# Transformer block: two half-step feed-forwards with token-generated low-rank terms around attention

A Trainium2 kernel in raw Bass for eight cores, and a series of changes to it. Each change is traced through the code, then its result is given.

For each of two sequences of 2048 tokens the kernel runs a feed-forward `f1`, attention in two halves of four heads, and a feed-forward `f2`, with the residual held in `R`. The tensor engine multiplies into eight PSUM banks, the scalar engine evicts them with Gelu, Exp, copies and scalings, and the vector engine applies the normalisation and adds results into `R`. In each feed-forward, tokens 1 to 16 produce the low-rank factors `o1z`, `E1`, `o2z` and `E2`, and the products `T` and `U` carry the scale column `scol`. Weights pass through three buffers `wb`, filled by DMAs from the GpSimd and Sync queues. `emit` runs twice: the first pass records the count each semaphore reaches at each key, and the second writes those counts into the waits that order the engines.

## The inputs

The reference program's inputs, by name, type and shape, before any split over the cores:

~~~text
L0_attn_x: float32 [16, 2048, 1024]
L0_attn_gamma: float32 [1024]
L0_attn_w_qkv: float32 [3072, 1024]
L0_attn_w_out: float32 [1024, 1024]
L0_ffn_W1: float32 [4096, 1024]
L0_ffn_b1: float32 [4096]
L0_ffn_W2: float32 [1024, 4096]
L0_ffn_b2: float32 [1024]
L0_ffn_scale: float32 []
~~~

## The kernel

This version passes the check below. Parts that the changes do not touch are left out, as marked.

~~~python
import contextlib
import numpy as np
import ml_dtypes
import concourse.bass as bass
import concourse.mybir as mybir
F32 = mybir.dt.float32
BF16 = mybir.dt.bfloat16
AF = mybir.ActivationFunctionType
ALU = mybir.AluOpType
AX = mybir.AxisListType
bfnp = ml_dtypes.bfloat16
DM = 1024
S = 2048
BPC = 2
H = 4096
CC = 8
HC = 32
DH = 128
NHALF = 2
HPH = 4
SCALE_ATTN = DH ** -0.5
CUSH = 30.0
NT = 1024
LN_EPS = 1e-5
KT0, V0, QT0, OA0 = 0, HPH * S, 2 * HPH * S, 3 * HPH * S
NSLAB = 24
SLABW = 4096
# ... lines 28 to 51 left out
class Sig:
    def __init__(self, sem, step, known):
        self.sem, self.step, self.known = sem, step, known
        self.seen, self.n = {}, 0
    def up(self, key):
        self.n += self.step
        self.seen[key] = self.n
        return self.step
    def at(self, key):
        return self.known[key] if self.known is not None else 1
COMPUTE_SIGS = (
# ... lines 63 to 68 left out
DMA_SIGS = ("ini", "b2out", "b2in", "xs0", "xs1", "xs2", "wl0", "wl1", "wl2", "wc0", "wc1", "wc2", "wst0", "wst1", "wst2") + tuple(
    f"xl{i}" for i in range(8)) + tuple(f"st{i}" for i in range(8))
def quads(st, seq, ti):
    out = [(0, 0), (1, 0), (0, 1), (1, 1)]
    if ti == 1 or (st == "f1" and seq > 0):
        out = [(0, 0), (0, 1), (1, 0), (1, 1)]
    return out + [(q, nh) for q in range(2, 8) for nh in range(2)]
def ff_bank(st, seq, ti, n):
    tile = seq * 4 + (0 if st == "f1" else 2) + ti
    return (80 * tile + n) % 6
# ... lines 79 to 94 left out
USES = weight_uses()
USE_NO = {name: n for n, (name, _, _, _) in enumerate(USES)}
PROJ = []
# ... lines 98 to 105 left out
NORMS = [(w, h, nb) for nb in range(4) for w in range(2) for h in range(HPH)]
NORM_AFTER = {0: [30 + (i * 18) // 32 for i in range(32)], 1: [16 + i for i in range(24)] + [40 + i for i in range(8)]}
UNITS = [(h, qb) for h in range(HPH) for qb in range(4)]
# ... lines 109 to 112 left out
        def push(item):
            pending.append(item)
            if len(pending) > 2:
                steps.append(("pv",) + pending.pop(0))
# ... lines 117 to 135 left out
STEPS = attn_steps()
S_BANK = (0, 1, 7)
LAST_G = {ui: gi for what, h, qb, kt, gi, ui in STEPS if what == "pv"}
def emit(tables):
    nc = bass.Bass("TRN2", target_bir_lowering=False)
    C = host_constants()
    xT = nc.dram_tensor("xT", [BPC, CC, 128, S], F32, kind="ExternalInput").ap()
    outT = nc.dram_tensor("outT", [BPC, CC, 128, S], F32, kind="ExternalOutput").ap()
    wall = nc.dram_tensor("wall", [NSLAB, 128, SLABW], F32, kind="ExternalInput").ap()
    b1h = nc.dram_tensor("b1h", [128, HC], F32, kind="ExternalInput").ap()
    b2h = nc.dram_tensor("b2h", [8, 128], F32, kind="ExternalInput").ap()
    gamh = nc.dram_tensor("gamh", [128, CC], F32, kind="ExternalInput").ap()
    scaleh = nc.dram_tensor("scaleh", [1, 1], F32, kind="ExternalInput").ap()
    consts = {k: nc.inline_tensor(v, name=k).ap() for k, v in C.items()}
    wsb = nc.dram_tensor("wsb", [NSLAB, 128, SLABW], BF16, kind="Internal").ap()
    b2scr = nc.dram_tensor("b2scr", [3, DM], BF16, kind="Internal").ap()
    with contextlib.ExitStack() as ctx:
        def sb(name, shape, dtype):
            return ctx.enter_context(nc.sbuf_tensor(name, shape, dtype))
        R = sb("R", [128, CC * S], F32)
        arena = sb("arena", [128, HC * NT], BF16)
        xn = sb("xn", [128, CC * S], BF16)
        wb = [sb(f"wb{i}", [128, SLABW], BF16) for i in range(3)]
# ... lines 159 to 163 left out
        E1 = sb("E1", [128, DM], BF16)
        o1z = sb("o1z", [128, CC * 128], BF16)
        E2 = sb("E2", [128, DM], BF16)
        o2z = sb("o2z", [128, CC * 32], BF16)
        lt = sb("lt", [19, DM], BF16)
        b1c = sb("b1c", [128, HC], F32)
        gamc = sb("gamc", [128, CC], F32)
        scol = sb("scol", [128, 1], F32)
        ident = sb("ident", [128, 128], BF16)
        meanb = sb("meanb", [128, 128], BF16)
# ... lines 174 to 176 left out
        sel = sb("sel", [19, SEL_W], BF16)
        cols = sb("cols", [128, 3], F32)
        nrm = sb("nrm", [128, 32], F32)
        nrx = sb("nrx", [128, 12], F32)
        negm = sb("negm", [128, HPH], F32)
        U = [pb[:, 0:512], pb[:, 512:1024]]
        T = pb[:, 1024:2048]
# ... lines 184 to 186 left out
        ps = [ctx.enter_context(nc.psum_tensor(f"ps{i}", [128, 512], F32)) for i in range(8)]
        p6b = ps[6][:, :].bitcast(BF16)
        g = {}
        for name in COMPUTE_SIGS:
            g[name] = Sig(ctx.enter_context(nc.semaphore(name=name)), 1, tables.get(name))
        for name in DMA_SIGS:
            g[name] = Sig(ctx.enter_context(nc.semaphore(name=name)), 16, tables.get(name))
        def rsl(cc, t0, w=512):
            return R[:, cc * S + t0: cc * S + t0 + w]
        def xsl(cc, t0):
            return xn[:, cc * S + t0: cc * S + t0 + 512]
        def h_act(hc, nh):
            return arena[:, hc * NT + nh * 512: hc * NT + (nh + 1) * 512]
        def r_ready(e, st, seq, n0):
            if st == "f1" and seq == 0:
                name = ("xs0", "xs1", "xs2", "xs2")[n0 // 512]
                e.wait_ge(g[name].sem, g[name].at(7 if name == "xs2" else 3))
            elif st == "f1":
                for cc in range(CC):
                    e.wait_ge(g[f"xl{cc}"].sem, g[f"xl{cc}"].at((seq, n0 // NT)))
            elif st == "at":
                e.wait_ge(g["res"].sem, g["res"].at((seq, "f1", CC - 1, n0)))
            else:
                e.wait_ge(g["resa"].sem, g["resa"].at((seq, 1, CC - 1, n0)))
        def landing(n):
            return g[f"wc{n % 3}" if USES[n][2] else f"wl{n % 3}"]
        def w_ready(e, name):
            n = USE_NO[name]
            loaded = landing(n)
            e.wait_ge(loaded.sem, loaded.at(n))
            return wb[n % 3]
        def tensor_program(pe):
            freed = {}
            def bank_free(b):
                if b in freed:
                    name, key = freed[b]
                    pe.wait_ge(g[name].sem, g[name].at(key))
            def ln(st, seq, n0):
                k = (st, seq, n0)
                bank_free(6)
                pe.wait_ge(g["add"].sem, g["add"].at((k, 6)))
                pe.matmul(ps[6][:, :], meanf[:, :], tB[:, :], start=True, stop=True).then_inc(
                    g["sum_mm"].sem, g["sum_mm"].up(k))
                freed[6] = ("sub", (k, CC - 1))
                yield
                bank_free(7)
                for cc in range(CC):
                    pe.wait_ge(g["sq"].sem, g["sq"].at((k, cc)))
                    pr = cc % 2
                    pe.matmul(ps[7][:, :], meanb[:, :], sqt[:, pr * 512:(pr + 1) * 512], start=(cc == 0),
                              stop=(cc == CC - 1)).then_inc(g["sq_mm"].sem, g["sq_mm"].up((k, cc)))
                    yield
                freed[7] = ("var", k)
            def lora_tokens(st, seq):
                f = (st, seq)
                pe.wait_ge(g["xnd"].sem, g["xnd"].at((st, seq, 0, CC - 1)))
                bank_free(6)
                for cc in range(CC):
                    i = pe.transpose(p6b[0:16, cc * 128:(cc + 1) * 128], xn[:, cc * S + 1: cc * S + 17], ident[:, :])
                i.then_inc(g["tr_mm"].sem, g["tr_mm"].up(f))
                freed[6] = ("lt_ev", f)
                yield
                pe.wait_ge(g["lt_ev"].sem, g["lt_ev"].at(f))
                for half in range(2):
                    b = 6 + half
                    bank_free(b)
                    for c4 in range(4):
                        cc = half * 4 + c4
                        i = pe.matmul(ps[b][:, c4 * 128:(c4 + 1) * 128], lt[0:16, cc * 128:(cc + 1) * 128],
                                      sel[0:16, SEL_O1:SEL_O1 + 128], start=True, stop=True)
                    i.then_inc(g["o1_mm"].sem, g["o1_mm"].up((f, half)))
                    freed[b] = ("o1_ev", (f, half))
                yield
                for half in range(2):
                    b = 6 + half
                    bank_free(b)
                    pe.matmul(ps[b][:, :], sel[0:16, SEL_E1:SEL_E1 + 128], lt[0:16, half * 512:(half + 1) * 512],
                              start=True, stop=True).then_inc(g["e1_mm"].sem, g["e1_mm"].up((f, half)))
                    freed[b] = ("e1_ev", (f, half))
                yield
            def lora_second(st, seq):
                f = (st, seq)
                bank_free(6)
                for qc in range(CC):
                    i = pe.matmul(ps[6][:, qc * 32:(qc + 1) * 32], lt[0:16, qc * 128:(qc + 1) * 128],
                                  sel[0:16, SEL_O2:SEL_O2 + 32], start=True, stop=True)
                i.then_inc(g["o2_mm"].sem, g["o2_mm"].up(f))
                freed[6] = ("o2_ev", f)
                pe.wait_ge(g["b2in"].sem, g["b2in"].at(0))
                for half in range(2):
                    b = 7 - half
                    bank_free(b)
                    for i2 in range(2):
                        i4 = half * 2 + i2
                        for j in range(4):
                            out = ps[b][32 * j:32 * j + 32, i2 * 256:(i2 + 1) * 256]
                            i = pe.matmul(out, sel[0:16, SEL_E2 + 32 * i4: SEL_E2 + 32 * i4 + 32], lt[0:16, j::4],
                                          start=True, stop=(j > 0))
                            if j == 0:
                                i = pe.matmul(out, sel[0:19, SEL_B:SEL_B + 32], lt[0:19, i4 * 256:(i4 + 1) * 256],
                                              start=False, stop=True)
                    i.then_inc(g["e2_mm"].sem, g["e2_mm"].up((f, half)))
                    freed[b] = ("e2_ev", (f, half))
            def t_block(st, seq, n0):
                pe.wait_ge(g["o1_ev"].sem, g["o1_ev"].at(((st, seq), 1)))
                pe.wait_ge(g["xnd"].sem, g["xnd"].at((st, seq, n0, CC - 1)))
                bank_free(7)
                for cc in range(CC):
                    i = pe.matmul(ps[7][:, :], o1z[:, cc * 128:(cc + 1) * 128], xsl(cc, n0), start=(cc == 0),
                                  stop=(cc == CC - 1))
                i.then_inc(g["t_mm"].sem, g["t_mm"].up((st, seq, n0)))
                freed[7] = ("t_ev", (st, seq, n0))
            def front(st, seq):
                yield from ln(st, seq, 0)
                yield from lora_tokens(st, seq)
                t_block(st, seq, 0)
                yield from ln(st, seq, 512)
            def second_phase_side(st, seq, ti):
                if st == "f1" and ti == 0:
                    for n0, idle in ((NT, 4), (NT + 512, 15)):
                        for _ in range(idle):
                            yield
                        yield from ln(st, seq, n0)
                    for _ in range(14):
                        yield
                    t_block(st, seq, NT)
                    yield
                    t_block(st, seq, NT + 512)
                elif st == "f1":
                    for n0, idle in ((0, 4), (512, 15)):
# ... lines 317 to 319 left out
                elif ti == 0:
                    for n0, idle in ((NT, 4), (NT + 512, 15)):
                        for _ in range(idle):
                            yield
                        yield from ln(st, seq, n0)
                    for _ in range(14):
                        yield
                    t_block(st, seq, NT)
                    yield
                    t_block(st, seq, NT + 512)
                elif seq + 1 < BPC:
                    for _ in range(4):
# ... lines 332 to 341 left out
            def ffn(st, seq):
                f = (st, seq)
                for ti in range(2):
                    t0 = ti * NT
                    t_late = ti == 0
                    for n, (q, nh) in enumerate(quads(st, seq, ti)):
# ... lines 348 to 350 left out
                        wt = w_ready(pe, ("w1", st, seq, ti, q))
                        pe.wait_ge(g["xnd"].sem, g["xnd"].at((st, seq, t0 + nh * 512, CC - 1)))
                        pe.wait_ge(g["t_ev"].sem, g["t_ev"].at((st, seq, t0 + nh * 512)))
                        if n == 0 and ti == 0:
                            pe.wait_ge(g["e1_ev"].sem, g["e1_ev"].at((f, 1)))
# ... lines 356 to 371 left out
                    def u_sums(nh):
                        pe.wait_ge(g["o2_ev"].sem, g["o2_ev"].at(f))
                        pe.wait_ge(g["gelu"].sem, g["gelu"].at((f, ti, 7, nh, 3)))
                        bank_free(7)
                        for qc in range(CC):
                            for j in range(4):
                                m = pe.matmul(ps[7][32 * j:32 * j + 32, :], o2z[:, qc * 32:(qc + 1) * 32],
                                              h_act(8 * j + qc, nh), start=(qc == 0), stop=(qc == CC - 1))
                        m.then_inc(g["u_mm"].sem, g["u_mm"].up((f, ti, nh)))
                        freed[7] = ("u_ev", (f, ti, nh))
                    u_sums(0)
                    for n in range(16):
# ... lines 384 to 394 left out
                        if n == 0:
                            pe.wait_ge(g["e2_ev"].sem, g["e2_ev"].at((f, 1)))
                        pe.wait_ge(g["u_ev"].sem, g["u_ev"].at((f, ti, nh)))
                        pe.matmul(ps[b][:, :], E2[:, oc * 128:(oc + 1) * 128], U[nh], start=False, stop=True).then_inc(
                            g["w2_mm"].sem, g["w2_mm"].up((f, ti, oc, nh)))
# ... lines 400 to 404 left out
            def attn(seq):
                for hh in range(NHALF):
                    a = (seq, hh)
                    def norms():
                        for i, (w, h, nb) in enumerate(NORMS):
                            b = 4 + i % 2
                            pe.wait_ge(g["nsq"].sem, g["nsq"].at((a, i)))
                            bank_free(b)
                            pe.matmul(ps[b][:, :], onesb[:, :], sqt[:, (i % 2) * 512:(i % 2 + 1) * 512], start=True,
                                      stop=True).then_inc(g["nrm_mm"].sem, g["nrm_mm"].up((a, i)))
                            freed[b] = ("nmax", (a, i))
                            yield
                    def ln_side():
                        yield
                        yield
                        yield from ln("at", seq, 1024)
                        for _ in range(7):
                            yield
                        yield from ln("at", seq, 1536)
                    lns = ln_side() if hh == 0 else iter(())
                    nrs = norms()
                    for n, (kind, h, nb) in enumerate(PROJ):
                        next(lns, None)
                        wt = w_ready(pe, ("at", seq, hh, "qkv".index(kind)))
                        if hh == 0:
                            pe.wait_ge(g["xnd"].sem, g["xnd"].at(("at", seq, nb * 512, CC - 1)))
                        b = n % 2
                        bank_free(b)
# ... lines 433 to 479 left out
                    wt = w_ready(pe, ("at", seq, hh, 3))
                    side = front("f2", seq) if hh == 1 else iter(())
                    for qb in range(4):
                        pe.wait_ge(g["oaev"].sem, g["oaev"].at((a, 12 + qb)))
# ... lines 484 to 494 left out
                    for _ in side:
                        pass
            pe.wait_ge(g["ini"].sem, g["ini"].at("all"))
            for seq in range(BPC):
                if seq == 0:
# ... lines 500 to 502 left out
                attn(seq)
                ffn("f2", seq)
        def scalar_program(act):
            held = {}
            def free(name):
                for s, k in held.get(name, ()):
                    act.wait_ge(g[s].sem, g[s].at(k))
            def ln(st, seq, n0):
# ... lines 511 to 523 left out
                act.wait_ge(g["var"].sem, g["var"].at(k))
                act.activation(rstd[:, :], tA[:, :], AF.Ln, bias=cols[:, 2:3] if st == "at" else cols[:, 1:2]).then_inc(
                    g["lnv"].sem, g["lnv"].up(k))
                act.wait_ge(g["lnv"].sem, g["lnv"].at(k))
                act.activation(rstd[:, :], rstd[:, :], AF.Exp, scale=-0.5).then_inc(g["rstd"].sem, g["rstd"].up(k))
                held["tA"] = [("xnd", (st, seq, n0, CC - 1))]
                held["rstd"] = [("xnd", (st, seq, n0, CC - 1))]
                yield
            def ln_all(st, seq, n0):
                for _ in ln(st, seq, n0):
                    pass
            def lora_tokens(st, seq):
                f = (st, seq)
                free("lt")
                act.wait_ge(g["tr_mm"].sem, g["tr_mm"].at(f))
                act.copy(lt[0:16, :], p6b[0:16, :]).then_inc(g["lt_ev"].sem, g["lt_ev"].up(f))
                free("o1z")
                for half in range(2):
                    act.wait_ge(g["o1_mm"].sem, g["o1_mm"].at((f, half)))
                    act.copy(o1z[:, half * 512:(half + 1) * 512], ps[6 + half][:, :]).then_inc(
                        g["o1_ev"].sem, g["o1_ev"].up((f, half)))
                for half in range(2):
                    act.wait_ge(g["e1_mm"].sem, g["e1_mm"].at((f, half)))
                    act.copy(E1[:, half * 512:(half + 1) * 512], ps[6 + half][:, :]).then_inc(
                        g["e1_ev"].sem, g["e1_ev"].up((f, half)))
            def lora_second(st, seq):
                f = (st, seq)
                free("E2")
                act.wait_ge(g["o2_mm"].sem, g["o2_mm"].at(f))
                act.copy(o2z[:, :], ps[6][:, 0:256]).then_inc(g["o2_ev"].sem, g["o2_ev"].up(f))
                for half in range(2):
                    act.wait_ge(g["e2_mm"].sem, g["e2_mm"].at((f, half)))
                    act.copy(E2[:, half * 512:(half + 1) * 512], ps[7 - half][:, :]).then_inc(
                        g["e2_ev"].sem, g["e2_ev"].up((f, half)))
                held["lt"] = [("e2_mm", (f, 1))]
            def t_block(st, seq, n0):
                free("T")
                act.wait_ge(g["t_mm"].sem, g["t_mm"].at((st, seq, n0)))
                act.mul(T[:, n0 % NT:n0 % NT + 512], ps[7][:, :], scol[:, 0:1]).then_inc(g["t_ev"].sem, g["t_ev"].up((st, seq, n0)))
            def front(st, seq):
                ln_all(st, seq, 0)
                lora_tokens(st, seq)
                t_block(st, seq, 0)
                ln_all(st, seq, 512)
            def ffn(st, seq):
                f = (st, seq)
                for ti in range(2):
                    t0 = ti * NT
                    t_late = ti == 0
                    for n, (q, nh) in enumerate(quads(st, seq, ti)):
                        if t_late and nh == 1:
                            t_block(st, seq, t0 + 512)
                            t_late = False
                        for i in range(4):
                            hc = q + 8 * i
                            act.wait_ge(g["h_mm"].sem, g["h_mm"].at((f, ti, q, nh, i)))
                            act.activation(h_act(hc, nh), ps[ff_bank(st, seq, ti, 4 * n + i)][:, :], AF.Gelu,
                                           bias=b1c[:, hc:hc + 1]).then_inc(
                                g["gelu"].sem, g["gelu"].up((f, ti, q, nh, i)))
                        if ti == 0 and n == 11:
                            lora_second(st, seq)
                    held["T"] = [("h_mm", (f, ti, 7, 1, 3))]
                    held["o1z"] = [("h_mm", (f, ti, 7, 1, 3))]
                    for nh in range(2):
                        free(f"U{nh}")
                        act.wait_ge(g["u_mm"].sem, g["u_mm"].at((f, ti, nh)))
                        act.activation(U[nh], ps[7][:, :], AF.Identity, scale=scol[:, 0:1], bias=cols[:, 0:1]).then_inc(g["u_ev"].sem, g["u_ev"].up((f, ti, nh)))
                        held[f"U{nh}"] = [("w2_mm", (f, ti, 7, nh))]
                    held["E2"] = [("w2_mm", (f, ti, 7, 1))]
                    if st == "f1" and ti == 1:
                        ln_all("at", seq, 0)
                        ln_all("at", seq, 512)
                    elif ti == 0:
                        ln_all(st, seq, NT)
                        ln_all(st, seq, NT + 512)
                        t_block(st, seq, NT)
                        t_block(st, seq, NT + 512)
                    elif seq + 1 < BPC:
                        ln_all("f1", seq + 1, 0)
# ... lines 603 to 605 left out
            def attn(seq):
                for hh in range(NHALF):
                    a = (seq, hh)
                    def norms():
                        for i, (w, h, nb) in enumerate(NORMS):
                            reg = KT0 if w else QT0
                            act.wait_ge(g["proj_ev"].sem, g["proj_ev"].at((a, PROJ.index(("k" if w else "q", h, nb)))))
                            free(f"sqt{i % 2}")
                            act.activation(sqt[:, (i % 2) * 512:(i % 2 + 1) * 512],
                                           arena[:, reg + h * S + nb * 512: reg + h * S + (nb + 1) * 512],
                                           AF.Square).then_inc(g["nsq"].sem, g["nsq"].up((a, i)))
                            held[f"sqt{i % 2}"] = [("nrm_mm", (a, i))]
                            yield
                    def ln_side():
                        yield from ln("at", seq, 1024)
                        for _ in range(6):
                            yield
                        yield from ln("at", seq, 1536)
                    lns = ln_side() if hh == 0 else iter(())
                    nrs = norms()
                    for n, (kind, h, nb) in enumerate(PROJ):
# ... lines 627 to 629 left out
                        if kind == "q":
                            i = act.mul(arena[:, QT0 + h * S + nb * 512: QT0 + h * S + (nb + 1) * 512], ps[n % 2][:, :],
                                        float(SCALE_ATTN))
                        elif kind == "k":
                            i = act.copy(arena[:, KT0 + h * S + nb * 512: KT0 + h * S + (nb + 1) * 512], ps[n % 2][:, :])
                        else:
                            i = act.copy(arena[:, V0 + h * 512: V0 + (h + 1) * 512], ps[n % 2][:, :])
                        i.then_inc(g["proj_ev"].sem, g["proj_ev"].up((a, n)))
                        for _ in range(NORM_AFTER[hh].count(n)):
# ... lines 639 to 644 left out
                    for what, h, qb, kt, gi, ui in STEPS:
                        if what == "s":
# ... lines 647 to 651 left out
                            act.activation(pb[:, p0 + w0:p0 + 512], ps[S_BANK[gi % 3]][:, w0:512], AF.Exp,
                                           bias=negm[:, h:h + 1]).then_inc(g["exp"].sem, g["exp"].up((a, gi)))
                held["T"] = [("pv_mm", (a, LAST_G[15]))]
                front("f2", seq)
            act.wait_ge(g["ini"].sem, g["ini"].at("all"))
            for seq in range(BPC):
                if seq == 0:
                    front("f1", 0)
                ffn("f1", seq)
                attn(seq)
                ffn("f2", seq)
        def vector_program(dve):
            held = {}
            def free(name):
                for s, k in held.get(name, ()):
                    dve.wait_ge(g[s].sem, g[s].at(k))
            def ln_sum(st, seq, n0):
                k = (st, seq, n0)
                r_ready(dve, st, seq, n0)
                free("tB")
                for j in range(7):
                    if j == 0:
                        i = dve.tensor_add(tB[:, :], rsl(0, n0), rsl(1, n0))
                    else:
                        dve.wait_ge(g["add"].sem, g["add"].at((k, j - 1)))
                        i = dve.tensor_add(tB[:, :], tB[:, :], rsl(j + 1, n0))
                    i.then_inc(g["add"].sem, g["add"].up((k, j)))
                held["tB"] = [("sum_mm", k)]
            def ln_var(st, seq, n0):
                k = (st, seq, n0)
                dve.wait_ge(g["musq"].sem, g["musq"].at(k))
                dve.wait_ge(g["sq_mm"].sem, g["sq_mm"].at((k, CC - 1)))
                dve.tensor_sub(tA[:, :], ps[7][:, :], tA[:, :]).then_inc(g["var"].sem, g["var"].up(k))
            def ln_apply(st, seq, n0):
                k = (st, seq, n0)
                dve.wait_ge(g["rstd"].sem, g["rstd"].at(k))
                free("tB")
                free(("xn", n0))
                for cc in range(CC):
                    t = tB if cc % 2 == 0 else tA
                    if cc >= 2:
                        dve.wait_ge(g["xnd"].sem, g["xnd"].at((st, seq, n0, cc - 2)))
                    dve.tensor_sub(t[:, :], rsl(cc, n0), ps[6][:, :]).then_inc(g["sub"].sem, g["sub"].up((k, cc)))
                    dve.wait_ge(g["sub"].sem, g["sub"].at((k, cc)))
                    if st == "at":
                        i = dve.scalar_tensor_tensor(xsl(cc, n0), t[:, :], gamc[:, cc:cc + 1], rstd[:, :], ALU.mult,
                                                     ALU.mult)
                    else:
                        i = dve.tensor_mul(xsl(cc, n0), t[:, :], rstd[:, :])
                    i.then_inc(g["xnd"].sem, g["xnd"].up((st, seq, n0, cc)))
                held["tB"] = [("xnd", (st, seq, n0, CC - 1))]
            def ln_all(st, seq, n0):
                ln_sum(st, seq, n0)
                ln_var(st, seq, n0)
                ln_apply(st, seq, n0)
            def second_phase_side(st, seq, ti):
                if st == "f1" and ti == 1:
                    todo = (("at", seq, 0), ("at", seq, 512))
                elif ti == 0:
                    todo = ((st, seq, NT), (st, seq, NT + 512))
                elif seq + 1 < BPC:
                    todo = (("f1", seq + 1, 0), ("f1", seq + 1, 512))
# ... lines 714 to 729 left out
            def ffn(st, seq):
                f = (st, seq)
                for ti in range(2):
                    t0 = ti * NT
                    for n0 in (t0, t0 + 512):
                        held[("xn", n0)] = [("h_mm", (f, ti, 7, 1, 3))]
                    side = second_phase_side(st, seq, ti)
                    next(side, None)
                    for n in range(16):
# ... lines 739 to 741 left out
                        dve.scalar_tensor_tensor(rsl(oc, n0), ps[ff_bank(st, seq, ti, 64 + n)][:, :], 0.5, rsl(oc, n0),
                                                 ALU.mult, ALU.add).then_inc(
                            g["res"].sem, g["res"].up((seq, st, oc, n0)))
                        next(side, None)
                    for _ in side:
                        pass
            def attn(seq):
                ln_all("at", seq, 1024)
                ln_all("at", seq, 1536)
                for hh in range(NHALF):
# ... lines 752 to 763 left out
                    if hh == 1 or seq > 0:
                        dve.wait_ge(g["exp"].sem, g["exp"].at(((seq, 0) if hh == 1 else (seq - 1, 1), LAST_G[15])))
                    dve.tensor_scalar(negm[:, :], nrx[:, 8:12], -1.01, float(CUSH), ALU.mult, ALU.add).then_inc(
                        g["nneg"].sem, g["nneg"].up(a))
                    for what, h, qb, kt, gi, ui in STEPS:
# ... lines 769 to 784 left out
                    for qb in range(4):
                        for oc in range(CC):
                            dve.wait_ge(g["op_mm"].sem, g["op_mm"].at((a, qb, oc)))
                            if hh == 1 and oc == 0:
                                dve.wait_ge(g["resa"].sem, g["resa"].at((seq, 0, CC - 1, qb * 512)))
                            dve.tensor_add(rsl(oc, qb * 512), rsl(oc, qb * 512),
                                           ps[(qb * 8 + oc) % 6][:, :]).then_inc(
                                g["resa"].sem, g["resa"].up((seq, hh, oc, qb * 512)))
                        if hh == 1 and qb == 0:
                            ln_sum("f2", seq, 0)
                ln_var("f2", seq, 0)
                ln_apply("f2", seq, 0)
                ln_all("f2", seq, 512)
            dve.wait_ge(g["ini"].sem, g["ini"].at("all"))
            dve.tensor_copy(b2p[:, 0:128], b2r[:, :]).then_inc(g["bias"].sem, g["bias"].up(0))
            dve.wait_ge(g["bias"].sem, g["bias"].at(0))
            dve.tensor_sub(b2t[:, :], b2r[:, :], b2p[:, 0:128]).then_inc(g["bias"].sem, g["bias"].up(1))
            dve.wait_ge(g["bias"].sem, g["bias"].at(1))
            dve.tensor_copy(b2p[:, 128:256], b2t[:, :]).then_inc(g["bias"].sem, g["bias"].up(2))
            dve.wait_ge(g["bias"].sem, g["bias"].at(2))
            dve.tensor_sub(b2p[:, 256:384], b2t[:, :], b2p[:, 128:256]).then_inc(g["bias"].sem, g["bias"].up(3))
            for seq in range(BPC):
                if seq == 0:
                    ln_all("f1", 0, 0)
                    ln_all("f1", 0, 512)
                ffn("f1", seq)
                attn(seq)
                ffn("f2", seq)
        def released(n):
            name = USES[n][0]
            if name[0] == "w1":
                _, st, seq, ti, q = name
                return "h_mm", ((st, seq), ti, q, 1, 3)
            if name[0] == "w2":
                _, st, seq, ti, oc = name
                return "w2_mm", ((st, seq), ti, oc, 1)
            _, seq, hh, m = name
            if m == 3:
                return "op_mm", ((seq, hh), 3, CC - 1)
            return "proj_mm", ((seq, hh), max(i for i, p in enumerate(PROJ) if p[0] == "qkv"[m]))
        def load_weights(e, n):
            name, slab, new, keep = USES[n]
            if n >= 3:
                s, k = released(n - 3)
                e.wait_ge(g[s].sem, g[s].at(k))
                if USES[n - 3][3]:
                    e.wait_ge(g[f"wst{n % 3}"].sem, g[f"wst{n % 3}"].at(n - 3))
            s = landing(n)
            if new:
                e.dma_start(wb[n % 3][:, :], wall[slab], max_dma_last_dim=4096).then_inc(s.sem, s.up(n))
            else:
                e.dma_start(wb[n % 3][:, :], wsb[slab]).then_inc(s.sem, s.up(n))
        def gpsimd_program(pool):
            for n, (name, slab, new, keep) in enumerate(USES):
                if new:
                    load_weights(pool, n)
            for seq in range(BPC):
                for ti in range(2):
                    for oc in range(CC):
                        pool.wait_ge(g["res"].sem, g["res"].at((seq, "f2", oc, ti * NT + 512)))
                        st = g[f"st{oc}"]
                        pool.dma_start(outT[seq][oc][:, ti * NT:(ti + 1) * NT], rsl(oc, ti * NT, NT)).then_inc(
                            st.sem, st.up((seq, ti)))
                    if seq + 1 < BPC:
                        for oc in range(CC):
                            st, ld = g[f"st{oc}"], g[f"xl{oc}"]
                            pool.wait_ge(st.sem, st.at((seq, ti)))
                            pool.dma_start(rsl(oc, ti * NT, NT), xT[seq + 1][oc][:, ti * NT:(ti + 1) * NT]).then_inc(
                                ld.sem, ld.up((seq + 1, ti)))
            for oc in range(CC):
                pool.wait_ge(g[f"st{oc}"].sem, g[f"st{oc}"].n)
        def sync_program(sp):
            R3 = R[:, :].rearrange("p (cc s) -> p cc s", cc=CC)
            for blk in range(2):
                for c in range(4):
                    s = g[f"xs{blk}"]
                    sp.dma_start(R3[:, 2 * c:2 * c + 2, blk * 512:(blk + 1) * 512],
                                 xT[0][2 * c:2 * c + 2, :, blk * 512:(blk + 1) * 512].rearrange(
                                     "c p s -> p c s")).then_inc(s.sem, s.up(c))
                if blk == 0:
                    ini = g["ini"]
                    for dst, src in ((cols, consts["cols_f32"]), (meanf, consts["mean_f32"]),
                                     (meanb, consts["mean_bf"]), (ident, consts["ident_bf"]),
                                     (sel, consts["sel_bf"]), (b1c, b1h), (gamc, gamh), (b2r, b2h),
                                     (onesb, consts["ones_bf"]), (tri, consts["tri_bf"]),
                                     (scol, scaleh[0:1, 0:1].broadcast_to([128, 1]))):
                        sp.dma_start(dst[:, :], src).then_inc(ini.sem, ini.up("all"))
            sp.wait_ge(g["bias"].sem, g["bias"].at(3))
            for r in range(3):
                sp.dma_start(b2scr[r].rearrange("(o p) -> o p", o=8), b2p[:, r * 128:(r + 1) * 128]).then_inc(
                    g["b2out"].sem, g["b2out"].up(r))
            sp.wait_ge(g["b2out"].sem, g["b2out"].at(2))
            sp.dma_start(lt[16:19, :], b2scr).then_inc(g["b2in"].sem, g["b2in"].up(0))
            for n, (name, slab, new, keep) in enumerate(USES):
                if n == 6:
                    for cc in range(CC):
                        s = g["xs2"]
                        sp.dma_start(rsl(cc, NT, NT), xT[0][cc][:, NT:S]).then_inc(s.sem, s.up(cc))
                if new and keep:
                    s = g[f"wst{n % 3}"]
                    sp.wait_ge(landing(n).sem, landing(n).at(n))
                    sp.dma_start(wsb[slab], wb[n % 3][:, :]).then_inc(s.sem, s.up(n))
                    stored[slab] = n
                elif not new:
                    m = stored[slab]
                    if n - m < 32:
                        sp.wait_ge(g[f"wst{m % 3}"].sem, g[f"wst{m % 3}"].at(m))
                    load_weights(sp, n)
        stored = {}
        with nc.Block() as block:
            block.tensor(tensor_program)
            block.scalar(scalar_program)
            block.vector(vector_program)
            block.gpsimd(gpsimd_program)
            block.sync(sync_program)
        counts = {name: s.seen for name, s in g.items()}
    return nc, counts
def build():
    _, counts = emit({})
    nc, _ = emit(counts)
    return nc
def weight_slabs(w_qkv, w_out, w1, w2):
    f32 = np.float32
    out = np.empty((NSLAB, 128, SLABW), f32)
    out[0:8] = np.asarray(w1, f32).reshape(4, 8, 128, CC, 128).transpose(1, 4, 0, 3, 2).reshape(8, 128, SLABW)
    out[8:16] = np.asarray(w2, f32).reshape(CC, 128, HC, 128).transpose(0, 3, 2, 1).reshape(8, 128, SLABW)
    qkv = np.asarray(w_qkv, f32).reshape(3, 2, 512, CC, 128).transpose(1, 0, 4, 3, 2).reshape(2, 3, 128, SLABW)
    wo = np.asarray(w_out, f32).reshape(DM, 2, 4, 128).transpose(1, 3, 2, 0).reshape(2, 128, SLABW)
    for hh in range(NHALF):
        out[16 + hh * 4:19 + hh * 4] = qkv[hh]
        out[19 + hh * 4] = wo[hh]
    return out
# ... lines 917 to 933 left out
def gather_outputs(results):
    outs = []
    for r in results:
        o = np.asarray(r["outT"]).reshape(BPC, DM, S).transpose(0, 2, 1)
        outs.append(o)
    return np.ascontiguousarray(np.concatenate(outs, axis=0))
from concourse.bass_utils import run_bass_kernel_spmd
def kernel(**inputs):
    maps = shard_inputs(**inputs)
    nc = build()
    res = run_bass_kernel_spmd(nc, maps, core_ids=list(range(8)))
    return gather_outputs(res.results)
~~~

## The check

Each version is built for the chip and then run in the instruction-level simulator with its race detector on. The run must end, and the outputs must be finite and agree with the reference within bounds. A version can fail by a data race (a PSUM bank conflict among them), a semaphore race, a deadlock, NaN or inf, wrong values, a read of memory that it has not written, or a refusal by the build. The simulator fills memory that was never written with NaN and refuses most reads of bytes that still belong to an earlier tile.

## Change 1, to the kernel above

~~~diff
--- before.py
+++ after.py
@@ -540,7 +540,7 @@
                 free("o1z")
                 for half in range(2):
                     act.wait_ge(g["o1_mm"].sem, g["o1_mm"].at((f, half)))
-                    act.copy(o1z[:, half * 512:(half + 1) * 512], ps[6 + half][:, :]).then_inc(
+                    act.mul(o1z[:, half * 512:(half + 1) * 512], ps[6 + half][:, :], scol[:, 0:1]).then_inc(
                         g["o1_ev"].sem, g["o1_ev"].up((f, half)))
                 for half in range(2):
                     act.wait_ge(g["e1_mm"].sem, g["e1_mm"].at((f, half)))
@@ -550,7 +550,7 @@
                 f = (st, seq)
                 free("E2")
                 act.wait_ge(g["o2_mm"].sem, g["o2_mm"].at(f))
-                act.copy(o2z[:, :], ps[6][:, 0:256]).then_inc(g["o2_ev"].sem, g["o2_ev"].up(f))
+                act.mul(o2z[:, :], ps[6][:, 0:256], scol[:, 0:1]).then_inc(g["o2_ev"].sem, g["o2_ev"].up(f))
                 for half in range(2):
                     act.wait_ge(g["e2_mm"].sem, g["e2_mm"].at((f, half)))
                     act.copy(E2[:, half * 512:(half + 1) * 512], ps[7 - half][:, :]).then_inc(
@@ -559,7 +559,7 @@
             def t_block(st, seq, n0):
                 free("T")
                 act.wait_ge(g["t_mm"].sem, g["t_mm"].at((st, seq, n0)))
-                act.mul(T[:, n0 % NT:n0 % NT + 512], ps[7][:, :], scol[:, 0:1]).then_inc(g["t_ev"].sem, g["t_ev"].up((st, seq, n0)))
+                act.copy(T[:, n0 % NT:n0 % NT + 512], ps[7][:, :]).then_inc(g["t_ev"].sem, g["t_ev"].up((st, seq, n0)))
             def front(st, seq):
                 ln_all(st, seq, 0)
                 lora_tokens(st, seq)
@@ -587,7 +587,7 @@
                     for nh in range(2):
                         free(f"U{nh}")
                         act.wait_ge(g["u_mm"].sem, g["u_mm"].at((f, ti, nh)))
-                        act.activation(U[nh], ps[7][:, :], AF.Identity, scale=scol[:, 0:1], bias=cols[:, 0:1]).then_inc(g["u_ev"].sem, g["u_ev"].up((f, ti, nh)))
+                        act.add(U[nh], ps[7][:, :], cols[:, 0:1]).then_inc(g["u_ev"].sem, g["u_ev"].up((f, ti, nh)))
                         held[f"U{nh}"] = [("w2_mm", (f, ti, 7, nh))]
                     held["E2"] = [("w2_mm", (f, ti, 7, 1))]
                     if st == "f1" and ti == 1:
~~~

The change moves the multiplication by `scol` from the evictions into `T` and `U` to the evictions into `o1z` and `o2z`, leaving a plain copy and an `act.add` of `cols[:, 0:1]`. Two things are to be checked: whether each path, through `T` and through `U`, carries `scol` exactly once, and whether `act.add` adds the `cols[:, 0:1]` column unscaled, per partition, as the former bias did.

`o1z` is now written as s times banks 6 and 7, where s is `scol[:, 0:1]`. `t_block` on the tensor engine waits for `o1_ev` of half 1, then sums eight products of `o1z` with `xsl(cc, n0)` into `ps[7]`. The sum is linear in `o1z`, so it holds s once, and the copy into `T` adds no factor. `o2z` holds s as well; `u_sums` waits for `o2_ev` before summing into `ps[7]`, and `E2` is a plain copy. The scalar program first waits for `ini`, whose eleven DMAs make 176 and include `scol`. Each path therefore carries s exactly once.

`cols` is `[128, 3]` in fp32, so `cols[:, 0:1]` is one value for each of the 128 partitions of `ps[7]` and `U[nh]`. The Trainium skill's page "ScalarE: Activation LUTs" gives func(scale * in + bias), with the bias an immediate or a per-partition pointer. The former line thus left the column unscaled. Now the sum arrives already scaled and `act.add` adds the same column to it, so `U[nh]` is again s times the sum plus the column.

Verdict: it passes the check.

Result: the version passed the check.

## Change 2, to the kernel above

~~~diff
--- before.py
+++ after.py
@@ -540,7 +540,7 @@
                 free("o1z")
                 for half in range(2):
                     act.wait_ge(g["o1_mm"].sem, g["o1_mm"].at((f, half)))
-                    act.copy(o1z[:, half * 512:(half + 1) * 512], ps[6 + half][:, :]).then_inc(
+                    act.mul(o1z[:, half * 512:(half + 1) * 512], ps[6 + half][:, :], scol[:, 0:1]).then_inc(
                         g["o1_ev"].sem, g["o1_ev"].up((f, half)))
                 for half in range(2):
                     act.wait_ge(g["e1_mm"].sem, g["e1_mm"].at((f, half)))
~~~

The change multiplies by `scol` while evicting `o1z` from PSUM, in place of a plain copy, and leaves the other evictions as they are. Two things are to be checked: whether the product that reaches `T` through `o1z` and `t_block` carries `scol` exactly once, and whether `scol` has landed, under the `ini` wait, before the first eviction into `o1z` reads it.

`o1z` is now written as s times banks 6 and 7, s being `scol[:, 0:1]`. `t_block` on the tensor engine waits for `o1_ev` of half 1 and sums eight products of `o1z` with `xsl(cc, n0)` into `ps[7]`; by linearity the bank holds sX, where X is the sum over an unscaled `o1z`. The eviction `act.mul(T[:, n0 % NT:n0 % NT + 512], ps[7][:, :], scol[:, 0:1])` is still there, so `T` receives s times sX. The kernel above puts sX into `T`. The factor now occurs twice, and where X is not 0 the two agree only for s equal to 0 or 1, whereas `scaleh` is an input of the kernel.

`scol` is filled by one of eleven DMAs that raise `ini` by 16 each, and the scalar program waits for 176 before `front("f1", 0)`. The eviction into `o1z` therefore reads landed data, and this place holds.

`ffn` waits for `t_ev` before its hidden products, and `h_mm` releases `T`. The low-rank term thus enters Gelu with weight s squared, and the wrong activations go on into `R` and `outT`.

Verdict: it gives wrong values.

Result: the version gave wrong values.

~~~text
output 0 (16, 2048, 1024): relative error 2.878e-02 (under 2e-2 is asked for); farthest at (13, 2, 314): -0.5749617218971252 for 1.4171319007873535
~~~

## Change 3, to the kernel above

~~~diff
--- before.py
+++ after.py
@@ -587,7 +587,7 @@
                     for nh in range(2):
                         free(f"U{nh}")
                         act.wait_ge(g["u_mm"].sem, g["u_mm"].at((f, ti, nh)))
-                        act.activation(U[nh], ps[7][:, :], AF.Identity, scale=scol[:, 0:1], bias=cols[:, 0:1]).then_inc(g["u_ev"].sem, g["u_ev"].up((f, ti, nh)))
+                        act.add(U[nh], ps[7][:, :], cols[:, 0:1]).then_inc(g["u_ev"].sem, g["u_ev"].up((f, ti, nh)))
                         held[f"U{nh}"] = [("w2_mm", (f, ti, 7, nh))]
                     held["E2"] = [("w2_mm", (f, ti, 7, 1))]
                     if st == "f1" and ti == 1:
~~~

The change replaces the scaled Identity activation that evicts `U[nh]` with an `act.add` of `cols[:, 0:1]`. Two things are to be checked: whether the product that reaches the output through `o2z`, `U` and `E2` still carries `scol` exactly once, and whether `act.add` takes `cols[:, 0:1]` as a per-partition operand and adds what the former bias added.

`o2z` is written by `act.copy(o2z[:, :], ps[6][:, 0:256])` and `E2` by plain copies of banks 7 and 6, so neither holds a factor s from `scol`. `u_sums` sums products of `o2z` with `h_act(8 * j + qc, nh)` into `ps[7]`; call the sum X. The former eviction made sX plus the column. `act.add(U[nh], ps[7][:, :], cols[:, 0:1])` makes X plus the column, so s occurs nowhere between `o2z` and `U`.

The matmul of `E2` with `U[nh]` accumulates this into the bank with `start=False`. The vector engine then adds 0.5 times the bank to `rsl(oc, n0)`. Each such addition is off by half of (1 - s) times the product of `E2` with X, in `f1` and in `f2`, for each `ti` and `nh`. Since `scaleh` is an input, s is not fixed at 1.

`cols` is `[128, 3]`, so `cols[:, 0:1]` gives one addend per partition of `ps[7]`. It was unscaled as a bias and is unscaled now, so that place holds. The missing factor alone carries wrong values through `R` into `outT`.

Verdict: it gives wrong values.

Result: the version gave wrong values.

~~~text
output 0 (16, 2048, 1024): relative error 3.406e+01 (under 2e-2 is asked for); farthest at (10, 2, 620): -940.042236328125 for 2.0394020080566406
~~~

## Change 4, on top of change 1

~~~diff
--- before.py
+++ after.py
@@ -550,7 +550,7 @@
                 f = (st, seq)
                 free("E2")
                 act.wait_ge(g["o2_mm"].sem, g["o2_mm"].at(f))
-                act.mul(o2z[:, :], ps[6][:, 0:256], scol[:, 0:1]).then_inc(g["o2_ev"].sem, g["o2_ev"].up(f))
+                act.copy(o2z[:, :], ps[6][:, 0:256]).then_inc(g["o2_ev"].sem, g["o2_ev"].up(f))
                 for half in range(2):
                     act.wait_ge(g["e2_mm"].sem, g["e2_mm"].at((f, half)))
                     act.copy(E2[:, half * 512:(half + 1) * 512], ps[7 - half][:, :]).then_inc(
@@ -587,7 +587,7 @@
                     for nh in range(2):
                         free(f"U{nh}")
                         act.wait_ge(g["u_mm"].sem, g["u_mm"].at((f, ti, nh)))
-                        act.add(U[nh], ps[7][:, :], cols[:, 0:1]).then_inc(g["u_ev"].sem, g["u_ev"].up((f, ti, nh)))
+                        act.activation(U[nh], ps[7][:, :], AF.Identity, scale=scol[:, 0:1], bias=cols[:, 0:1]).then_inc(g["u_ev"].sem, g["u_ev"].up((f, ti, nh)))
                         held[f"U{nh}"] = [("w2_mm", (f, ti, 7, nh))]
                     held["E2"] = [("w2_mm", (f, ti, 7, 1))]
                     if st == "f1" and ti == 1:
~~~

The change makes the eviction into `o2z` a plain copy again and restores the Identity activation with scale `scol` and bias `cols[:, 0:1]` for `U[nh]`. Two things are to be checked: whether the path through `o2z` and `U` carries `scol` exactly once with the bias unscaled, and whether the path through `o1z` and `T`, whose evictions stay as they were, also carries it exactly once.

`o2z` is again a plain copy of `ps[6][:, 0:256]`, and `u_sums` waits for `o2_ev` before it sums `o2z` against `h_act(8 * j + qc, nh)` into `ps[7]`, which therefore holds an unscaled sum X. The eviction takes `scale=scol[:, 0:1]` and `bias=cols[:, 0:1]`. By the Trainium skill's page "ScalarE: Activation LUTs" the engine forms scale * in + bias, so `U[nh]` is sX plus the column, with s the value in `scol`. `E2` is a plain copy. The path carries s once and the column stays unscaled, which is what the version it starts from computes by scaling `o2z`.

`o1z` is written by `act.mul` with `scol[:, 0:1]`, so it holds s. `t_block` waits for `o1_ev` of half 1, its eight matmuls carry that one factor into `ps[7]`, and the eviction into `T` is `act.copy`, which adds none. `scol` is loaded under `ini`, and the scalar program waits for its 176 counts before either eviction. This path carries s once too, though it is applied at a different stage from the other.

Verdict: it passes the check.

Result: the version passed the check.
